# A change to a kernel

A Trainium2 kernel in raw Bass. Each change is traced through the code before it is run; then its result is given, and at the end why.

## The inputs

From the reference program:

~~~python
kernel_name = 'mk_seq_postln_d1_jaxref_r4_98ecc4'
~~~

The reference program's inputs, by name, type and shape:

~~~text
L0_attn_hidden: float32 [8, 512, 512]
L0_attn_time_decay: float32 [512]
L0_attn_time_first: float32 [512]
L0_attn_time_mix_key: float32 [1, 1, 512]
L0_attn_time_mix_value: float32 [1, 1, 512]
L0_attn_time_mix_receptance: float32 [1, 1, 512]
L0_attn_Wk: float32 [512, 512]
L0_attn_Wv: float32 [512, 512]
L0_attn_Wr: float32 [512, 512]
L0_attn_Wo: float32 [512, 512]
L0_ffn_router_w: float32 [8, 512]
L0_ffn_down_w: float32 [8, 16, 512]
L0_ffn_up_w: float32 [8, 512, 16]
~~~

## The kernel

This version passes the check below. Parts that the changes do not touch are left out, as marked.

~~~python
import math
from contextlib import ExitStack
import concourse.bass as bass
from concourse import mybir
F32 = mybir.dt.float32
F32R = mybir.dt.float32r
ALU = mybir.AluOpType
ACT = mybir.ActivationFunctionType
AX = mybir.AxisListType
NB, T, H = 8, 512, 512
C = H // 128
NT = T // 128
E, I = 8, 16
EI = E * I
HD = EI + E
U = NB * C
LAST = NB - 1
NEG = -1e38
EPS = 1e-5
NKT = 4
NRW = 7
CLIP = 22.0
E_CLIP = math.exp(-CLIP)
TABLES = "natural_log_exp_and_others"
def rwkv_moe_postln(nc, x, xt, vec, wk, wv, wr, wo, dr, up, tri, out):
    with ExitStack() as ctx:
        def sb(name, shape, dt=F32):
            return ctx.enter_context(nc.sbuf_tensor(name, shape, dt))
        def bank(name):
            return ctx.enter_context(nc.psum_tensor(name, [128, 512], F32))
        def sem(name):
            return ctx.enter_context(nc.semaphore(name))
        WKH, WKL = sb("WKH", [128, C, H], F32R), sb("WKL", [128, C, H], F32R)
        WVH, WVL = sb("WVH", [128, C, H], F32R), sb("WVL", [128, C, H], F32R)
        WRH, WRL = sb("WRH", [128, C, H], F32R), sb("WRL", [128, C, H], F32R)
        WOH, WOL = sb("WOH", [128, C, H], F32R), sb("WOL", [128, C, H], F32R)
        DR = sb("DR", [128, C, HD])
        UP = sb("UP", [128, H])
        IDN = sb("IDN", [128, 128])
        TRI = sb("TRI", [128, E * E])
        VEC = sb("VEC", [128, 5, C])
        CST = sb("CST", [128, 4, C])
        XT = sb("XT", [128, C, T + 1])
        XN = [sb(f"XN{i}", [128, NT, H]) for i in range(2)]
        D = sb("D", [128, C, T])
        KT = sb("KT", [128, NKT, T])
        KH, KL = sb("KH", [128, C, T], F32R), sb("KL", [128, C, T], F32R)
        VH, VL = sb("VH", [128, C, T], F32R), sb("VL", [128, C, T], F32R)
        RH, RL = sb("RH", [128, C, T], F32R), sb("RL", [128, C, T], F32R)
        M = sb("M", [128, T + 1])
        EX = sb("EX", [128, 2, T])
        NUM, DEN = sb("NUM", [128, T + 1]), sb("DEN", [128, T + 1])
        NU, DQ = sb("NU", [128, T]), sb("DQ", [128, T])
        JUNK = sb("JUNK", [128, T])
        RW = sb("RW", [128, NRW, T])
        TH, TL = sb("TH", [128, C, 128], F32R), sb("TL", [128, C, 128], F32R)
        X1T = sb("X1T", [128, C, T])
        HS = [sb(f"HS{i}", [128, NT, HD]) for i in range(2)]
        AGT = sb("AGT", [128, T])
        GS = sb("GS", [128, 3, NT * E])
        GM = sb("GM", [128, 3, NT])
        SUM1, SQ1, LV1, RS1, NM1 = (sb(n + "1", [128, 3 * NT]) for n in ("SUM", "SQ", "LV", "RS", "NM"))
        ST, MV = sb("ST", [128, 7, 6]), sb("MV", [128, 7, 2])
        SQ2, LV2, RS2 = (sb(n + "2", [128, 3 * NT]) for n in ("SQ", "LV", "RS"))
        SUMU, NMU, ZERO = sb("SUMU", [128, 1]), sb("NMU", [128, 1]), sb("ZERO", [128, 1])
        PK = [bank("PK0"), bank("PK1")]
        PV, PR = bank("PV"), bank("PR")
        PP, PH, PT, PU = bank("PP"), bank("PH"), bank("PT"), bank("PU")
        TD, NTD, CC, QB = (CST[:, i, :] for i in range(4))
        def full(b, which, c):
            if b == 0:
                flat = [h[:, :, :].rearrange("p n h -> p (n h)")[:, 0:T] for h in (DR, *HS)]
                return ((RW[:, 2, :], flat[0], JUNK[:, :], KT[:, 3, :]), [RW[:, 3 + i, :] for i in range(C)],
                        (AGT[:, :], UP[:, :], flat[1], flat[2]))[which][c]
            if which == 2:
                return D[:, c, :]
            return KT[:, (C * (2 * (b - 1) + which) + c) % NKT, :]
        def xn_at(t):
            b, n = divmod(t, NT)
            return XT[:, n, 1:T + 1] if b == LAST else XN[b % 2][:, n, :]
        def col(t):
            b, n = divmod(t, NT)
            i = NT * (2 if b == LAST else b % 2) + n
            return slice(i, i + 1)
        STEPS = [(b, 0, NT) for b in range(LAST)] + [(LAST, 0, NT // 2), (LAST, NT // 2, NT)]
        spare = EX[:, :, :].rearrange("p a t -> p (a t)")
        def step_of(t):
            b, n = divmod(t, NT)
            return b + (b == LAST and n >= NT // 2)
        class Part:
            def __init__(self, k):
                self.b, lo, hi = STEPS[k]
                self.tiles, self.n = range(NT * self.b + lo, NT * self.b + hi), hi - lo
                tail = self.b == LAST
                hs = spare[:, 0:NT * HD].rearrange("p (n h) -> p n h", n=NT) if tail else HS[self.b % 2]
                gs = spare[:, 640:736].rearrange("p (i e) -> p i e", i=3) if tail else GS
                gm = spare[:, 768:780].rearrange("p (i n) -> p i n", i=3) if tail else GM
                s1, s2, pairs = (M, DEN, NUM) if tail else (X1T[:, 0, :], X1T[:, 1, :], X1T[:, 1, :])
                self.s1, self.s2 = (a[:, EI * lo:EI * hi] for a in (s1, s2))
                self.gt, self.eq = (pairs[:, o + E * E * lo:o + E * E * hi] for o in (0, 256))
                self.hs = hs[:, lo:hi, :]
                self.gs = [gs[:, i, E * lo:E * hi] for i in range(3)]
                self.gm = [gm[:, i, lo:hi] for i in range(3)]
                self.agt = (DQ if tail else NU if k == LAST - 1 else AGT)[:, 128 * lo:128 * hi]
                self.turned_at = ((PK[0], PH)[lo // 2] if tail else PP if k == LAST - 1 else PU)[:, 0:128 * (hi - lo)]
            def tiled(self, a):
                return a.rearrange("p (n h) -> p n h", n=self.n)
        PARTS = [Part(k) for k in range(len(STEPS))]
        def tail_bank(t, *banks):
            return banks[t % NT][:, :]
        def projected_at(t):
            if t // NT == LAST:
                return tail_bank(t, PP, PT, PK[0], PH)
            return (PU if t // NT == LAST - 1 and t % 2 else PP)[:, :]
        def turned_at(t):
            return tail_bank(t, PK[1], PV, PK[1], PV) if t // NT == LAST else PT[:, :]
        def x1t_at(t):
            b, n = divmod(t, NT)
            if b == LAST:
                return D[:, :, 128 * n:128 * n + 128]
            if b == 0:
                return AGT[:, :].rearrange("p (c t) -> p c t", c=C)
            return X1T[:, 2 + t % 2, :].rearrange("p (c t) -> p c t", c=C)
        def hidden_at(t):
            return ((PR, PP)[t % 2] if t // NT == LAST else PH)[:, 0:HD]
        def up_at(t):
            if t // NT == LAST:
                return tail_bank(t, PT, PK[0], PK[1], PV)
            if t // NT == LAST - 1:
                return tail_bank(t, PV, PR, PP, PU)
            return tail_bank(t, PU, PT, PK[0], PU) if t // NT == LAST - 2 else PU[:, :]
        MEASURED = [NT * LAST + 1, NT * LAST + 2, NT * LAST + 3]
        MEASURED1 = [NT * LAST + 1, NT * LAST + 3]
        FINISHED = [NT * LAST + 1, NT * LAST + 3]
        def normalised(t):
            return t + 1 - sum(m <= t for m in FINISHED)
        def squared(t, measured):
            return t + 1 - sum(m <= t for m in measured)
        def hs_at(t):
            p = PARTS[step_of(t)]
            return p.hs[:, t - p.tiles[0], :]
        FIRST, SPLIT = NT, NT * (LAST - 1)
        def rw_at(u):
            b, c = divmod(u, C)
            return 2 * (C - 1) - c if b % 2 else c
        def half_at(b, c):
            return C - 1 - c if b % 2 else c
        def halved(t):
            return min(t, SPLIT) - FIRST
        def sems(names):
            return {n: sem("s_" + n) for n in names.split()}
        q = sems("vec ws00 ws01 ws02 ws10 ws11 ws12 ws20 ws21 ws22 wo dr up tri out0 out1 out2 out3 xt0 xt1 xt2 xt3 xn0 xn1 xn2 xn3 xm0 xm1 xm2 xm3 "
                 "wot woh wol th tl cm idn etd td cc hw lwk lwv lwr z0 d0 "
                 "d kt hi lo k v r kc vc rc m w rl eb ea eq den p num bb c e rr t g ln f rw "
                 "wo_ res st1 mv1 sq1 lv1 rs1 nm1 nrp tr x1t h hc gx gm gd gr gs gw gt ge gq ga gk gg "
                 "sa se sl sg sh agd agt agc up_ res2 st2 mv2 sq2 lv2 rs2 nrm2 fin upx upm upc")
        block = ctx.enter_context(nc.Block())
        SLOTS = range(U)
        def tiles_of(s):
            if s < C:
                return []
            if s < C * LAST:
                return [s - C]
            return list(range(NT * (LAST - 1), NT * LAST))[2 * (s - C * LAST):2 * (s - C * LAST) + 2]
        def batch(b):
            return 0 <= b < NB
        def gated(s):
            if s == U - 1:
                return LAST - 1
            return s // C - 2 if s % C == 1 and batch(s // C - 2) else None
        @block.sync
        def _(eng):
            def load_xt(b, c):
                if b:
                    eng.wait_ge(q["kt"], 3 * C * (b - 1) + 2 * C + c + 1)
                eng.dma_start(XT[:, c, 1:T + 1], xt[b, 128 * c:128 * c + 128, :]).then_inc(q[f"xt{c}"], 16)
            def load_xn(b, n):
                if b == LAST:
                    eng.wait_ge(q["kt"], 3 * C * NB)
                    eng.dma_start(XT[:, n, 1:T + 1], x[b, 128 * n:128 * n + 128, :]).then_inc(q[f"xt{n}"], 16)
                    return
                if b >= 2:
                    eng.wait_ge(q[f"out{n}"], 16 * (b - 1))
                eng.dma_start(XN[b % 2][:, n, :], x[b, 128 * n:128 * n + 128, :])\
                   .then_inc(q[f"x{'nm'[b % 2]}{n}"], 16)
            def store(b, n):
                if NT * b + n in FINISHED:
                    eng.wait_ge(q["fin"], FINISHED.index(NT * b + n) + 1)
                else:
                    eng.wait_ge(q["nrm2"], normalised(NT * b + n))
                eng.dma_start(out[b, 128 * n:128 * n + 128, :], xn_at(NT * b + n)).then_inc(q[f"out{n}"], 16)
            def load_w(dst, src, s, lo=0, hi=H):
                eng.dma_start(dst[:, :, lo:hi], src.rearrange("(c p) n -> p c n", p=128)[:, :, lo:hi])\
                   .then_inc(q[s], 16)
            eng.dma_start(VEC[:, :, :], vec).then_inc(q["vec"], 16)
            for c in range(C):
                load_xt(0, c)
            for i, (lo, hi) in enumerate(((0, 128), (128, 256), (256, H))):
                load_w(X1T, wk, f"ws0{i}", lo, hi)
                load_w(XN[0], wv, f"ws1{i}", lo, hi)
                load_w(XN[1], wr, f"ws2{i}", lo, hi)
            for c in range(C):
                load_xt(1, c)
            eng.dma_start(TRI[:, :], tri).then_inc(q["tri"], 16)
            eng.wait_ge(q["lwk"], 1)
            eng.wait_ge(q["k"], C)
            load_w(X1T, wo, "wo")
            load_w(DR, dr, "dr", 0, HD)
            eng.wait_ge(q["lwv"], C)
            eng.wait_ge(q["v"], C)
            for n in range(NT):
                load_xn(0, n)
            for c in range(C):
                load_xt(2, c)
            eng.wait_ge(q["lwr"], C)
            eng.wait_ge(q["r"], C)
            for n in range(NT):
                load_xn(1, n)
            eng.dma_start(UP[:, :], up).then_inc(q["up"], 16)
            for b in range(1, LAST):
                if b == LAST - 1:
                    eng.wait_ge(q["lo"], 3 * C * (LAST - 1) + 2 * C)
                    load_w(KT, wo, "wot")
                if b >= 2:
                    store(b - 2, 0)
                    load_xn(b, 0)
                for c in range(C):
                    if b + 2 <= LAST:
                        load_xt(b + 2, c)
                for n in range(1, NT if b >= 2 else 0):
                    store(b - 2, n)
                    load_xn(b, n)
            for n in range(NT):
                load_xn(LAST, n)
            for b in range(LAST - 2, NB):
                for n in range(NT):
                    store(b, n)
            for n in range(NT):
                eng.wait_ge(q[f"out{n}"], 16 * NB)
        @block.tensor
        def _(eng):
            def whole(dst, stage, u, which):
                o = slice(128 * u, 128 * u + 128)
                eng.wait_ge(q[f"ws{which}{min(u, 2)}"], 16)
                for c in range(C):
                    if u == 0:
                        eng.wait_ge(q["kt"], C * which + c + 1)
                    last = eng.matmul(dst[:, :], stage[:, c, o], full(0, which, c), start=(c == 0), stop=(c == C - 1))
                return last
            def split(dst, weights, high, low, u, which, freed):
                b, j = divmod(u, C)
                o = slice(128 * j, 128 * j + 128)
                wh, wl = weights
                first = j == 0
                if b == 1:
                    eng.wait_ge(q["hw"], which + 1)
                    eng.wait_ge(q[("lwk", "lwv", "lwr")[which]], j + 1 if which else 1)
                for c in range(C):
                    if first:
                        eng.wait_ge(q["hi"], C * (3 * (b - 1) + which) + c + 1)
                    eng.matmul(dst[:, :], wh[:, c, o], high[:, c, :], start=(c == 0), stop=False)
                    eng.matmul(dst[:, :], wl[:, c, o], high[:, c, :], start=False, stop=False)
                    if first:
                        eng.wait_ge(q["lo"], C * (3 * (b - 1) + which) + c + 1)
                    last = eng.matmul(dst[:, :], wh[:, c, o], low[:, c, :], start=False, stop=(c == C - 1))
                    if j == C - 1 and c < C - 1:
                        last.then_inc(q[freed], 1)
                return last
            def key(u):
                if u >= 2:
                    eng.wait_ge(q["num"], u - 1)
                last = split(PK[u % 2], (WKH, WKL), KH, KL, u, 0, "kc") if u >= C else whole(PK[u % 2], X1T, u, 0)
                last.then_inc(q["k"], 1)
            def value(u):
                eng.wait_ge(q["c"], u)
                last = split(PV, (WVH, WVL), VH, VL, u, 1, "vc") if u >= C else whole(PV, XN[0], u, 1)
                last.then_inc(q["v"], 1)
            def rec(u):
                eng.wait_ge(q["rw"], u)
                last = split(PR, (WRH, WRL), RH, RL, u, 2, "rc") if u >= C else whole(PR, XN[1], u, 2)
                last.then_inc(q["r"], 1)
            def projected(t, chunks):
                b, n = divmod(t, NT)
                for c in chunks:
                    last = eng.matmul(projected_at(t), RW[:, rw_at(C * b + c), 128 * n:128 * n + 128],
                                      (X1T if b == 0 else KT)[:, c, :], start=(c == 0), stop=(c == C - 1))
                return last
            def project(t):
                b, n = divmod(t, NT)
                if t == 0:
                    eng.wait_ge(q["wo"], 16)
                else:
                    eng.wait_ge(q["res"], t - (b == LAST - 1 and n == 1))
                if b == LAST - 1 and n == 1:
                    eng.wait_ge(q["res2"], NT * (LAST - 2))
                if FIRST <= t < SPLIT:
                    if t == FIRST:
                        eng.wait_ge(q["woh"], 1)
                        eng.wait_ge(q["wol"], 2)
                    eng.wait_ge(q["th"], halved(t + 1))
                    for c in range(C):
                        i = half_at(b, c)
                        eng.matmul(PP[:, :], TH[:, i, :], WOH[:, c, :], start=(c == 0), stop=False)
                        eng.matmul(PP[:, :], TH[:, i, :], WOL[:, c, :], start=False, stop=False)
                    eng.wait_ge(q["tl"], halved(t + 1))
                    for c in range(C):
                        last = eng.matmul(PP[:, :], TL[:, half_at(b, c), :], WOH[:, c, :], start=False, stop=(c == C - 1))
                    last.then_inc(q["wo_"], 1)
                    return
                if n == 0:
                    eng.wait_ge(q["rw"], C * (b + 1))
                if t == SPLIT:
                    eng.wait_ge(q["wot"], 16)
                projected(t, range(C)).then_inc(q["wo_"], 1)
            def project_most(t):
                n = t % NT
                eng.wait_ge(q["rw"], U - 1)
                if n == 0:
                    eng.wait_ge(q["res"], NT * LAST)
                elif n == 1:
                    eng.wait_ge(q["x1t"], NT * LAST)
                elif n == 2:
                    eng.wait_ge(q["num"], U - 1)
                else:
                    eng.wait_ge(q["hc"], NT * LAST)
                projected(t, range(C - 1))
            def project_rest(t):
                eng.wait_ge(q["rw"], U)
                projected(t, range(C - 1, C)).then_inc(q["wo_"], 1)
            def turn(t):
                b, n = divmod(t, NT)
                if t == 0:
                    eng.wait_ge(q["idn"], 1)
                elif b < LAST:
                    eng.wait_ge(q["x1t"], t)
                elif n == 0:
                    eng.wait_ge(q["num"], U)
                elif n == 1:
                    eng.wait_ge(q["c"], U)
# ... lines 340 to 363 left out
            def ffn_turn(k):
# ... lines 365 to 376 left out
                for n in range(p.n):
                    o = slice(128 * n, 128 * n + 128)
                    last = eng.transpose(p.turned_at[:, o], p.s2[:, o], IDN[:, :])
                last.then_inc(q["agt"], 1)
            def ffn_up(t):
                b, n = divmod(t, NT)
                k = step_of(t)
                o = 128 * (t - PARTS[k].tiles[0])
                if t == 0:
                    eng.wait_ge(q["upc"], 1)
                eng.wait_ge(q["agc"], k + 1)
                if b == LAST and n == 0:
                    eng.wait_ge(q["res2"], NT * (LAST - 2) + 2)
                elif b == LAST and n == NT - 1:
                    eng.wait_ge(q["res2"], NT * (LAST - 1) + 1)
                elif b == LAST - 1 and n == 0:
                    eng.wait_ge(q["x1t"], NT * LAST + 4)
                elif b == LAST - 1 and n < NT - 1:
                    eng.wait_ge(q["hc"], NT * LAST + 2 + n)
                elif b == LAST - 2 and 0 < n < NT - 1:
                    eng.wait_ge(q["res"], NT * LAST + 1 + n)
                elif LAST - 2 <= b < LAST and n:
                    eng.wait_ge(q["res2"], NT * (LAST - 2) + (1 if b == LAST - 2 else NT))
                elif b < LAST:
                    eng.wait_ge(q["res2"], t)
                eng.matmul(up_at(t), PARTS[k].agt[:, o:o + 128], UP[:, :],
                           start=True, stop=True).then_inc(q["up_"], 1)
            eng.wait_ge(q["z0"], 1)
            for _ in range(5):
                eng.matmul(PP[:, :], RW[:, 0, 0:128], RW[:, 0, :], start=True, stop=True)
            key(0)
            key(1)
            value(0)
            for s in SLOTS:
                b, j = divmod(s, C)
                t2, t3 = NT * (b - 2), NT * (b - 3)
                now, past = tiles_of(s), tiles_of(s - 1)
                if 0 < s < U - 1:
                    key(s + 1)
                if j == 0 and s == C * LAST:
                    for t in now[:1]:
                        project(t)
                if j == 0 and batch(b - 3) and s == C * LAST:
                    ffn_up(t3 + 3)
                rec(s)
                if j == 0 and batch(b - 3) and s < C * LAST:
                    ffn_up(t3 + 3)
                if j == 0 and s < C * LAST:
                    for t in now[:1]:
                        project(t)
                if j == 3 and s < U - 1 and batch(b - 2):
                    ffn_up(t2 + 1)
                if j == 2 and s < U - 2 and batch(b - 2):
                    ffn_turn(b - 2)
                for t in past[:1]:
                    turn(t)
                for t in now[:1] if j else []:
                    project(t)
                if j == 3 and s < U - 1 and batch(b - 2):
                    ffn_up(t2 + 2)
                if s < U - 1:
                    value(s + 1)
                for t in past[:1]:
                    hidden(t)
                for t in past[1:] if s < U - 1 else []:
                    turn(t)
                for t in now[1:]:
                    project(t)
                for t in past[1:] if s == U - 3 else []:
                    hidden(t)
                if s == U - 2:
                    ffn_turn(b - 2)
                if j == 2 and s < U - 2 and batch(b - 2):
                    ffn_up(t2)
            t5, t6, t7 = (NT * (LAST - i) for i in (2, 1, 0))
            hidden(t6 + 3)
# ... lines 453 to 459 left out
            ffn_turn(LAST - 1)
            ffn_up(t5)
            project_most(t7 + 3)
            project_rest(t7 + 3)
            turn(t7 + 1)
            hidden(t7)
            ffn_up(t5 + 1)
            turn(t7 + 2)
            hidden(t7 + 1)
            ffn_up(t5 + 2)
            turn(t7 + 3)
            hidden(t7 + 2)
            ffn_up(t5 + 3)
            hidden(t7 + 3)
            ffn_up(t6)
            ffn_turn(LAST)
            ffn_up(t6 + 1)
            ffn_up(t6 + 2)
            ffn_turn(LAST + 1)
            ffn_up(t6 + 3)
            for t in range(t7, NT * NB):
                ffn_up(t)
        @block.scalar
        def _(eng):
            eng.preload_act_table_set(TABLES)
            def act(s, *a, **k):
                eng.activation(*a, **k).then_inc(q[s], 1)
            def decay_gates(u):
                j, w, ex = u % C, PK[u % 2], EX
                eng.wait_ge(q["w"], u + 1)
                if u:
                    eng.wait_ge(q["num"], u)
                    eng.wait_ge(q["bb"], u)
                    eng.wait_ge(q["e"], u)
                if u == 0:
                    eng.wait_ge(q["cc"], 2)
                act("rl", ex[:, 0, :], w[:, :], ACT.Relu, scale=-1.0)
                act("rl", ex[:, 1, :], w[:, :], ACT.Relu, bias=QB[:, j:j + 1], scale=-1.0)
                act("rl", w[:, :], w[:, :], ACT.Relu)
            def decay_exps(u):
                w, ex = PK[u % 2], EX
                eng.wait_ge(q["rl"], 3 * u + 1)
                act("eb", ex[:, 0, :], ex[:, 0, :], ACT.Exp, scale=-1.0)
                eng.wait_ge(q["rl"], 3 * u + 3)
                act("ea", w[:, :], w[:, :], ACT.Exp, scale=-1.0)
                act("eq", ex[:, 1, :], ex[:, 1, :], ACT.Exp, bias=CLIP, scale=-1.0)
            def receptance(u):
                eng.wait_ge(q["r"], u + 1)
                act("rr", PR[:, :], PR[:, :], ACT.Relu, bias=CLIP)
                eng.wait_ge(q["rr"], u + 1)
                act("t", PR[:, :], PR[:, :], ACT.Exp, scale=-1.0)
            def log_g(u):
                eng.wait_ge(q["g"], u + 1)
                act("ln", PR[:, :], PR[:, :], ACT.Ln, scale=math.exp(CLIP))
            def factor(u):
                eng.wait_ge(q["ln"], u + 1)
                act("f", PR[:, :], PR[:, :], ACT.Exp, scale=-1.0)
            def highs(b, which, chunks=range(C)):
                high, done, freed = ((KH, "k", "kc"), (VH, "v", "vc"), (RH, "r", "rc"))[which]
                for c in chunks:
                    eng.wait_ge(q["kt"], C * (3 * b + which) + c + 1)
                    if b > 1 and c < C - 1:
                        eng.wait_ge(q[freed], (C - 1) * (b - 2) + c + 1)
                    elif b > 1:
                        eng.wait_ge(q[done], C * b)
                    act("hi", high[:, c, :], full(b, which, c), ACT.Copy)
# ... lines 526 to 531 left out
                    eng.wait_ge(q["res"], t + 1)
                    act("sq1", JUNK[:, :], xn_at(t), ACT.Square, bias=SUM1[:, col(t)], scale=-float(H),
                        accum_out=SQ1[:, col(t)])
                    eng.wait_ge(q["sq1"], squared(t, MEASURED1))
                    act("lv1", LV1[:, col(t)], SQ1[:, col(t)], ACT.Ln, bias=EPS, scale=float(H) ** -3)
                eng.wait_ge(q["lv1"], t + 1)
                act("rs1", RS1[:, col(t)], LV1[:, col(t)], ACT.Exp, scale=-0.5)
            def spread2(t, n=1):
                cols = slice(col(t).start, col(t).start + n)
                if t in MEASURED:
                    i = MEASURED.index(t)
                    eng.wait_ge(q["mv2"], i + n)
                    eng.activation(LV2[:, cols], MV[:, i:i + n, 1], ACT.Ln, bias=EPS).then_inc(q["lv2"], n)
                else:
                    for u in range(t, t + n):
                        eng.wait_ge(q["res2"], u + 1)
                        act("sq2", JUNK[:, :] if u == t else KT[:, 0, :], xn_at(u), ACT.Square, accum_out=SQ2[:, col(u)])
                    eng.wait_ge(q["sq2"], squared(t + n - 1, MEASURED))
                    eng.activation(LV2[:, cols], SQ2[:, cols], ACT.Ln, bias=EPS, scale=1.0 / H).then_inc(q["lv2"], n)
                eng.wait_ge(q["lv2"], t + n)
                eng.activation(RS2[:, cols], LV2[:, cols], ACT.Exp, scale=-0.5).then_inc(q["rs2"], n)
            def turned(t):
                eng.wait_ge(q["tr"], t + 1)
                if t == NT * LAST:
                    eng.wait_ge(q["lo"], 3 * C * LAST)
                elif t == FIRST:
                    eng.wait_ge(q["wol"], 2)
                elif t and t < FIRST:
                    eng.wait_ge(q["h"], t)
                elif FIRST + 2 <= t < NT * LAST:
                    eng.wait_ge(q["h"], t - 1)
                act("x1t", x1t_at(t), turned_at(t).rearrange("p (c t) -> p c t", c=C), ACT.Copy)
            def halve(t):
                b, n = divmod(t, NT)
                eng.wait_ge(q["rw"], C * (b + 1))
                eng.wait_ge(q["wo_"], t)
                i = NRW - C if b % 2 else 0
                act("th", TH[:, :, :], RW[:, i:i + C, 128 * n:128 * n + 128], ACT.Copy)
            def hidden_copy(t):
                eng.wait_ge(q["h"], t + 1)
                act("hc", hs_at(t), hidden_at(t), ACT.Copy)
            def ffn_in(k):
                p = PARTS[k]
                eng.wait_ge(q["hc"], p.tiles[-1] + 1)
                eng.wait_ge(q["agd"], min(k, LAST))
                act("sa", p.tiled(p.s1), p.hs[:, :, 0:EI], ACT.Relu, bias=CLIP)
                eng.wait_ge(q["gd"], k + 1)
                act("gx", p.gs[0], p.gs[0], ACT.Exp)
                eng.wait_ge(q["sa"], k + 1)
                act("se", p.s1, p.s1, ACT.Exp, scale=-1.0)
                eng.wait_ge(q["se"], k + 1)
                act("sl", p.s1, p.s1, ACT.Ln, bias=1.0, scale=math.exp(CLIP))
                eng.wait_ge(q["sl"], k + 1)
                act("sg", p.s1, p.s1, ACT.Exp, scale=-1.0)
            def ffn_out(k):
                p = PARTS[k]
                eng.wait_ge(q["agt"], k + 1)
                if k < LAST - 1:
                    eng.wait_ge(q["up_"], NT * k)
                elif k == LAST - 1:
                    eng.wait_ge(q["rw"], U)
                act("agc", p.agt, p.turned_at, ACT.Copy)
            eng.wait_ge(q["vec"], 16)
            act("etd", NTD, VEC[:, 0, :], ACT.Exp)
            def high_weights(i):
                stage, high = ((X1T, WKH), (XN[0], WVH), (XN[1], WRH))[i]
                for n in range(3):
                    eng.wait_ge(q[f"ws{i}{n}"], 16)
                act("hw", high[:, :, :], stage[:, :, :], ACT.Copy)
            decay_gates(0)
            decay_exps(0)
            high_weights(0)
            high_weights(1)
            for s in SLOTS:
                b, j = divmod(s, C)
                t2, t3 = NT * (b - 2), NT * (b - 3)
                now, past = tiles_of(s), tiles_of(s - 1)
                k = gated(s)
                for t in past[1:]:
                    spread(t)
                if j == 0 and batch(b - 3):
                    spread2(t3 + 2)
                if j == 3 and s < U - 1 and batch(b - 2):
                    spread2(t2)
                if j == 2 and batch(b + 1):
                    highs(b + 1, 0)
                if j == 3 and batch(b + 1):
                    highs(b + 1, 1)
                if k is not None and s < U - 1:
                    ffn_in(k)
                if j == 2 and s < U - 2 and batch(b - 2):
                    ffn_out(b - 2)
                receptance(s)
                if s == U - 1:
                    hidden_copy(NT * LAST - 1)
                for t in past[:1]:
                    turned(t)
                if j == 3 and b and batch(b + 1):
                    highs(b + 1, 2, range(2))
                if 2 * C <= s < C * LAST:
                    log_g(s)
                    factor(s)
                if s < U - 1:
                    decay_gates(s + 1)
                if not 2 * C <= s < C * LAST:
                    log_g(s)
                    factor(s)
                if j == 3 and b and batch(b + 1):
                    highs(b + 1, 2, range(2, C))
                for t in past[1:]:
                    turned(t)
                if s < U - 1:
                    decay_exps(s + 1)
                if s == 0:
                    high_weights(2)
                for t in now[:1] if j == 3 and b < LAST - 1 else []:
                    halve(t + 1)
                for t in past[:1]:
                    hidden_copy(t)
                if j == 3 and s < U - 1 and batch(b - 2):
                    spread2(t2 + 1)
                for t in now[:1]:
                    spread(t)
                for t in now[:1] if j < 3 and 1 < b < LAST else []:
                    halve(t + 1)
                if s == C:
                    eng.wait_ge(q["wo"], 16)
                    act("woh", WOH[:, :, :], X1T[:, :, :], ACT.Copy)
                if j == 0 and batch(b - 3):
                    spread2(t3 + 3)
                if s == 3:
                    highs(1, 2)
                if s == 2 * C:
                    eng.wait_ge(q["up"], 16)
# ... lines 666 to 698 left out
        def _(eng):
            def scan_max(u):
                j = u % C
                eng.wait_ge(q["k"], u + 1)
                eng.wait_ge(q["w"], u)
                eng.tensor_tensor_scan(M[:, 1:T + 1], TD[:, j:j + 1].to_broadcast([128, T]), PK[u % 2][:, :], NEG,
                                       ALU.add, ALU.max).then_inc(q["m"], 1)
            def lead(u):
                j, pk = u % C, PK[u % 2]
                eng.wait_ge(q["m"], u + 1)
                eng.scalar_tensor_tensor(out=pk[:, :], in0=pk[:, :], scalar=NTD[:, j:j + 1],
                                         in1=M[:, 0:T], op0=ALU.add, op1=ALU.subtract).then_inc(q["w"], 1)
            def scan_den(u):
                eng.wait_ge(q["eb"], u + 1)
                eng.wait_ge(q["ea"], u + 1)
                eng.wait_ge(q["e"], u)
                eng.tensor_tensor_scan(DEN[:, 1:T + 1], PK[u % 2][:, :], EX[:, 0, :], 0.0, ALU.mult, ALU.add)\
                   .then_inc(q["den"], 1)
            def value_kept(u):
                b = EX[:, 0, :]
                eng.wait_ge(q["v"], u + 1)
                eng.wait_ge(q["den"], u + 1)
                eng.tensor_tensor(b, b, PV[:, :], ALU.mult).then_inc(q["p"], 1)
            def value_now(u):
                eng.wait_ge(q["eq"], u + 1)
                eng.wait_ge(q["p"], u + 1)
                eng.tensor_tensor(PV[:, :], EX[:, 1, :], PV[:, :], ALU.mult).then_inc(q["bb"], 1)
            def scan_num(u):
                eng.wait_ge(q["p"], u + 1)
                eng.wait_ge(q["c"], u)
                eng.tensor_tensor_scan(NUM[:, 1:T + 1], PK[u % 2][:, :], EX[:, 0, :], 0.0, ALU.mult, ALU.add)\
                   .then_inc(q["num"], 1)
            def numerator(u):
                eng.wait_ge(q["num"], u + 1)
                eng.wait_ge(q["bb"], u + 1)
                eng.wait_ge(q["rw"], u)
                eng.tensor_tensor(NU[:, :], NUM[:, 0:T], PV[:, :], ALU.add).then_inc(q["c"], 1)
            def gate(u):
                eng.wait_ge(q["e"], u + 1)
                eng.wait_ge(q["t"], u + 1)
                eng.scalar_tensor_tensor(out=PR[:, :], in0=PR[:, :], scalar=E_CLIP, in1=DQ[:, :],
                                         op0=ALU.add, op1=ALU.mult).then_inc(q["g"], 1)
            def weigh(u):
                eng.wait_ge(q["f"], u + 1)
                eng.wait_ge(q["c"], u + 1)
                if u >= NRW:
                    over = NT * ((u - NRW) // C + 1)
                    if FIRST < over <= SPLIT:
                        eng.wait_ge(q["tl"], halved(over))
                    else:
                        eng.wait_ge(q["wo_"], over)
                eng.tensor_tensor(RW[:, rw_at(u), :], NU[:, :], PR[:, :], ALU.mult).then_inc(q["rw"], 1)
            def mix(b, which, c):
                if b:
                    eng.wait_ge(q["d"], C // 2 + C * (b - 1) + c + 1)
                else:
                    eng.wait_ge(q["d0" if c % 2 else "d"], c // 2 + 1)
                if b and which < 2:
                    i = C * (2 * (b - 1) + which) + c
                    if i >= NKT:
                        eng.wait_ge(q["lo"], C * (3 * ((i - NKT) // (2 * C))) + (i - NKT) % (2 * C) + 1)
                if b == 1 and which == 0 and c == 3:
                    eng.wait_ge(q["k"], C)
                eng.scalar_tensor_tensor(out=full(b, which, c), in0=D[:, c, :], scalar=VEC[:, 2 + which, c:c + 1],
                                         in1=XT[:, c, 0:T], op0=ALU.mult, op1=ALU.add).then_inc(q["kt"], 1)
            def mixes(b, which, *chunks):
                if batch(b):
                    for c in chunks:
                        mix(b, which, c)
            def residual(t):
                b, n = divmod(t, NT)
                if b == LAST:
                    eng.wait_ge(q[f"xt{n}"], 16 * (NB + 1))
                else:
                    eng.wait_ge(q[f"x{'nm'[b % 2]}{n}"], 16 * (b // 2 + 1))
                eng.wait_ge(q["wo_"], t + 1)
                eng.scalar_tensor_tensor(out=xn_at(t), in0=projected_at(t), scalar=1.0, in1=xn_at(t), op0=ALU.mult,
                                         op1=ALU.add, accum_out=SUM1[:, col(t)]).then_inc(q["res"], 1)
            def residual2(t):
                eng.wait_ge(q["up_"], t + 1)
                eng.tensor_tensor(xn_at(t), up_at(t), xn_at(t), ALU.add).then_inc(q["res2"], 1)
            def moments(t):
                i = MEASURED1.index(t)
                eng.wait_ge(q["res"], t + 1)
                eng.bn_stats(ST[:, 5 + i, :], xn_at(t)).then_inc(q["st1"], 1)
                eng.wait_ge(q["st1"], i + 1)
                eng.bn_aggr(MV[:, 5 + i, :], ST[:, 5 + i, :]).then_inc(q["mv1"], 1)
            def finish(t):
                eng.wait_ge(q["rs2"], t + 1)
                eng.tensor_scalar(xn_at(t), xn_at(t), RS2[:, col(t)], None, ALU.mult).then_inc(q["fin"], 1)
            def moments2(t):
                i = MEASURED.index(t)
                eng.wait_ge(q["res2"], t + 1)
                eng.bn_stats(ST[:, i, :], xn_at(t)).then_inc(q["st2"], 1)
                eng.wait_ge(q["st2"], i + 1)
                eng.bn_aggr(MV[:, i, :], ST[:, i, :]).then_inc(q["mv2"], 1)
            def over(a, n):
                return a.unsqueeze(2).to_broadcast([128, n, E])
            def gate_scores(k):
                p = PARTS[k]
                eng.wait_ge(q["hc"], p.tiles[-1] + 1)
                eng.tensor_reduce(p.gm[0], p.hs[:, :, EI:HD], AX.X, ALU.max).then_inc(q["gm"], 1)
                eng.wait_ge(q["gm"], k + 1)
                eng.tensor_tensor(p.tiled(p.gs[0]), p.hs[:, :, EI:HD], over(p.gm[0], p.n), ALU.subtract)\
                   .then_inc(q["gd"], 1)
            def gate_top(k):
                p = PARTS[k]
                def pick(i):
                    return p.hs[:, :, EI:HD].unsqueeze(i).to_broadcast([128, p.n, E, E])
# ... lines 808 to 833 left out
            def silu(k):
                p = PARTS[k]
                eng.wait_ge(q["sg"], k + 1)
                eng.tensor_tensor(p.tiled(p.s1), p.tiled(p.s1), p.hs[:, :, 0:EI], ALU.mult).then_inc(q["sh"], 1)
                eng.wait_ge(q["sh"], k + 1)
                eng.wait_ge(q["gg"], k + 1)
                a, o = (s.rearrange("p (n i) -> p n i", i=I) for s in (p.s1, p.s2))
                eng.tensor_tensor(o, a, p.gs[2].unsqueeze(2).to_broadcast([128, p.n * E, I]), ALU.mult)\
                   .then_inc(q["agd"], 1)
            eng.memset(RW[:, 0, :], 0.0).then_inc(q["z0"], 1)
            eng.memset(M[:, 0:1], NEG).then_inc(q["z0"], 1)
            eng.memset(DEN[:, 0:1], 0.0).then_inc(q["z0"], 1)
            eng.memset(NUM[:, 0:1], 0.0).then_inc(q["z0"], 1)
            eng.wait_ge(q["z0"], 4)
            eng.wait_ge(q["etd"], 1)
            eng.tensor_scalar(TD, NTD, -1.0, None, ALU.mult).then_inc(q["td"], 1)
            eng.wait_ge(q["td"], 1)
            eng.tensor_tensor(CC, TD, VEC[:, 1, :], ALU.add).then_inc(q["cc"], 1)
            eng.wait_ge(q["cc"], 1)
            eng.tensor_scalar(QB, CC, -1.0, CLIP, ALU.mult, ALU.add).then_inc(q["cc"], 1)
            def difference(c):
                eng.wait_ge(q[f"xt{c}"], 16)
                if c == 1:
                    eng.wait_ge(q["cm"], 1)
                eng.tensor_tensor(D[:, c, :], XT[:, c, 1:T + 1], XT[:, c, 0:T], ALU.subtract).then_inc(q["d0"], 1)
            def low_weights():
                eng.wait_ge(q["hw"], 1)
                eng.tensor_tensor(WKL[:, :, :], X1T[:, :, :], WKH[:, :, :].bitcast(F32), ALU.subtract)\
                   .then_inc(q["lwk"], 1)
            difference(1)
            mixes(0, 0, 0, 1)
# ... lines 865 to 871 left out
            for s in SLOTS:
                b, j = divmod(s, C)
                t2, t3 = NT * (b - 2), NT * (b - 3)
                now, past = tiles_of(s), tiles_of(s - 1)
                k = gated(s)
                scan_den(s)
# ... lines 878 to 881 left out
                for t in past[1:]:
                    residual(t)
                if j == 0 and batch(b - 3):
                    residual2(t3 + 3)
                if j == 3 and s < U - 1 and batch(b - 2):
                    residual2(t2 + 1)
                if j == 1 and b:
                    mixes(b + 1, 0, 3)
                if 2 * C <= s < C * LAST:
                    gate(s)
                if s < U - 1:
                    scan_max(s + 1)
                    lead(s + 1)
                if k is not None and s < U - 1:
                    gate_top(k)
                if s == 2:
                    mixes(1, 0, 3)
                if j == 2 and b:
                    mixes(b + 1, 1, 0, 1)
                if j == 3 and b:
                    mixes(b + 1, 2, 0, 1)
                if not 2 * C <= s < C * LAST:
                    gate(s)
                if s == 1:
                    mixes(1, 0, 0, 1, 2)
                if j == 2:
                    mixes(b + 1, 1, *((2,) if b else (0, 1)))
                if j == 3:
                    mixes(b + 1, 2, *((2,) if b else (0, 1, 2)))
                if s == U - 1:
                    gate_scores(LAST - 1)
                if s == 0:
                    low_weights()
                weigh(s)
                for t in now[:1]:
                    residual(t)
                if j == 0 and b:
                    mixes(b + 1, 0, 0, 1, 2)
                if j == 2:
                    mixes(b + 1, 1, *((3,) if b else (2, 3)))
                    if s < U - 2 and batch(b - 2):
                        residual2(t2)
                if j == 3:
                    mixes(b + 1, 2, 3)
                    if s < U - 1 and batch(b - 2):
                        residual2(t2 + 2)
                if k is not None and s < U - 1:
                    silu(k)
                if s < U - 2 and gated(s + 1) is not None:
                    gate_scores(gated(s + 1))
            t5, t6, t7 = (NT * (LAST - i) for i in (2, 1, 0))
            gate_top(LAST - 1)
            residual(t7)
            silu(LAST - 1)
            residual(t7 + 1)
            moments(t7 + 1)
            residual(t7 + 2)
            residual2(t5)
            residual(t7 + 3)
            moments(t7 + 3)
# ... lines 942 to 962 left out
        def _(eng):
            def difference(b, c):
                if b == 0 and c == 0:
                    eng.wait_ge(q["cm"], 1)
                eng.wait_ge(q[f"xt{c}"], 16 * (b + 1))
                if b >= 2:
                    eng.wait_ge(q["lo"], 3 * C * (b - 2) + 2 * C + c + 1)
                eng.tensor_tensor(D[:, c, :], XT[:, c, 1:T + 1], XT[:, c, 0:T], ALU.subtract).then_inc(q["d"], 1)
            def lows(b, which, chunks=range(C)):
                hi, lo = ((KH, KL), (VH, VL), (RH, RL))[which]
                for c in chunks:
                    eng.wait_ge(q["hi"], C * (3 * (b - 1) + which) + c + 1)
                    eng.tensor_tensor(lo[:, c, :], full(b, which, c), hi[:, c, :].bitcast(F32), ALU.subtract)\
                       .then_inc(q["lo"], 1)
            def low_of_tile(t):
                b, n = divmod(t, NT)
                eng.wait_ge(q["th"], halved(t + 1))
                if t > FIRST:
                    eng.wait_ge(q["wo_"], t)
                i = NRW - C if b % 2 else 0
                eng.tensor_tensor(TL[:, :, :], RW[:, i:i + C, 128 * n:128 * n + 128], TH[:, :, :].bitcast(F32),
                                  ALU.subtract).then_inc(q["tl"], 1)
            def denominator(u):
                eng.wait_ge(q["den"], u + 1)
                eng.wait_ge(q["eq"], u + 1)
                eng.wait_ge(q["g"], u)
                eng.tensor_tensor(DQ[:, :], DEN[:, 0:T], EX[:, 1, :], ALU.add).then_inc(q["e"], 1)
            def normalise(t):
                i = MEASURED1.index(t) if t in MEASURED1 else None
                total, scale = (SUM1[:, col(t)], -1.0 / H) if i is None else (MV[:, 5 + i, 0:1], -1.0)
                eng.wait_ge(q["rs1"], t + 1)
                eng.tensor_scalar(NM1[:, col(t)], total, RS1[:, col(t)], scale, ALU.mult, ALU.mult)\
                   .then_inc(q["nm1"], 1)
                eng.wait_ge(q["nm1"], t + 1)
                eng.tensor_scalar(xn_at(t), xn_at(t), RS1[:, col(t)], NM1[:, col(t)], ALU.mult, ALU.add)\
                   .then_inc(q["nrp"], 1)
            def normalise2(t):
                eng.wait_ge(q["rs2"], t + 1)
                eng.tensor_scalar(xn_at(t), xn_at(t), RS2[:, col(t)], ZERO[:, :], ALU.mult, ALU.add)\
                   .then_inc(q["nrm2"], 1)
            eng.memset(XT[:, :, 0:1], 0.0).then_inc(q["cm"], 1)
            eng.memset(IDN[:, :], 0.0).then_inc(q["cm"], 1)
            eng.memset(ZERO[:, :], 0.0).then_inc(q["cm"], 1)
            eng.wait_ge(q["cm"], 3)
            eng.affine_select(out=IDN[:, :], in_=IDN[:, :], compare_op=ALU.not_equal, fill=1.0, base=0,
                              pattern=[[-1, 128]], channel_multiplier=1).then_inc(q["idn"], 1)
            difference(0, 0)
            difference(0, 2)
            def low_weights(i, *blocks):
                stage, high, low, done = ((XN[0], WVH, WVL, "lwv"), (XN[1], WRH, WRL, "lwr"))[i - 1]
                eng.wait_ge(q["hw"], i + 1)
                for j in blocks:
                    o = slice(128 * j, 128 * j + 128)
                    eng.tensor_tensor(low[:, :, o], stage[:, :, o], high[:, :, o].bitcast(F32), ALU.subtract)\
                       .then_inc(q[done], 1)
            for s in SLOTS:
                b, j = divmod(s, C)
                t2, t3 = NT * (b - 2), NT * (b - 3)
                now, past = tiles_of(s), tiles_of(s - 1)
                denominator(s)
                for t in past[1:]:
                    normalise(t)
                if C <= s < 2 * C - 1:
                    low_weights(2, s - C + 1)
                if j == 0 and batch(b + 1):
                    for c in range(C):
                        difference(b + 1, c)
                if s == 1:
                    low_weights(1, *range(C))
                if j == 0 and batch(b - 3):
                    normalise2(t3 + 2)
                if j == 2 and batch(b + 1):
                    lows(b + 1, 0)
                if j == 3 and batch(b + 1):
                    lows(b + 1, 1)
                if s == 3:
                    low_weights(2, 0)
                if j == 3 and batch(b - 2) and s < U - 1:
                    normalise2(t2)
                if j == 3 and batch(b + 1):
                    lows(b + 1, 2)
                for t in now[:1] if j == 3 and b < LAST - 1 else []:
                    low_of_tile(t + 1)
                for t in now[:1]:
                    normalise(t)
                for t in now[:1] if j < 3 and 1 < b < LAST else []:
                    low_of_tile(t + 1)
                if s in (C + 1, C + 2):
                    eng.wait_ge(q["woh"], 1)
                    o = slice(2 * j - 2, 2 * j)
                    eng.tensor_tensor(WOL[:, o, :], X1T[:, o, :], WOH[:, o, :].bitcast(F32), ALU.subtract)\
                       .then_inc(q["wol"], 1)
                if j == 0 and batch(b - 3):
                    normalise2(t3 + 3)
                if j == 3 and batch(b - 2) and s < U - 1:
                    normalise2(t2 + 1)
                if s == 2 * C:
                    eng.wait_ge(q["upx"], 1)
                    eng.tensor_scalar(NMU[:, :], SUMU[:, :], -1.0 / H, None, ALU.mult).then_inc(q["upm"], 1)
                    eng.wait_ge(q["upm"], 1)
                    eng.tensor_scalar(UP[:, :], UP[:, :], NMU[:, :], None, ALU.add).then_inc(q["upc"], 1)
            t5, t6, t7 = (NT * (LAST - i) for i in (2, 1, 0))
            for n in range(NT - 1):
                normalise(t7 + n)
            normalise2(t5)
            normalise(t7 + 3)
            for t in range(t5 + 1, NT * NB):
                if t not in FINISHED:
                    normalise2(t)
def kernel(L0_attn_hidden, L0_attn_time_decay, L0_attn_time_first, L0_attn_time_mix_key,
           L0_attn_time_mix_value, L0_attn_time_mix_receptance, L0_attn_Wk, L0_attn_Wv, L0_attn_Wr,
           L0_attn_Wo, L0_ffn_router_w, L0_ffn_down_w, L0_ffn_up_w):
    import numpy as np
    import concourse.bacc as bacc
    from concourse.bass_utils import run_bass_kernel_spmd
    x = np.ascontiguousarray(L0_attn_hidden)
    rows = [np.asarray(a).reshape(C, 128) for a in
# ... lines 1080 to 1082 left out
    arrays = {
# ... lines 1084 to 1088 left out
        "wr": np.ascontiguousarray(L0_attn_Wr),
        "wo": np.ascontiguousarray(L0_attn_Wo),
        "dr": np.ascontiguousarray(np.concatenate([down, np.asarray(L0_ffn_router_w)]).T),
        "up": np.ascontiguousarray(np.asarray(L0_ffn_up_w).transpose(0, 2, 1).reshape(EI, H)),
# ... lines 1093 to 1095 left out
    args = [nc.dram_tensor("in_" + n, a.shape, mybir.dt.from_np(a.dtype), kind="ExternalInput").ap()
            for n, a in arrays.items()]
    out = nc.dram_tensor("out_0", (NB, T, H), F32, kind="ExternalOutput").ap()
# ... lines 1099 to 1102 left out
~~~

## The check

Each version is built for the chip and then run in the instruction-level simulator with its race detector on. The run must end, and the outputs must be finite and agree with the reference within bounds. A version can fail by a data race, a semaphore race, a deadlock, NaN or inf, wrong values, a read of memory that it has not written, or a refusal by the build. The simulator fills memory that was never written with NaN and refuses most reads of bytes that still belong to an earlier tile.

## Change 1, to the kernel above

~~~diff
--- before.py
+++ after.py
@@ -150,7 +150,7 @@
         def sems(names):
             return {n: sem("s_" + n) for n in names.split()}
         q = sems("vec ws00 ws01 ws02 ws10 ws11 ws12 ws20 ws21 ws22 wo dr up tri out0 out1 out2 out3 xt0 xt1 xt2 xt3 xn0 xn1 xn2 xn3 xm0 xm1 xm2 xm3 "
-                 "wot woh wol th tl cm idn etd td cc hw lwk lwv lwr z0 d0 "
+                 "wot woh wol wol1 th tl cm idn etd td cc hw lwk lwv lwr z0 d0 "
                  "d kt hi lo k v r kc vc rc m w rl eb ea eq den p num bb c e rr t g ln f rw "
                  "wo_ res st1 mv1 sq1 lv1 rs1 nm1 nrp tr x1t h hc gx gm gd gr gs gw gt ge gq ga gk gg "
                  "sa se sl sg sh agd agt agc up_ res2 st2 mv2 sq2 lv2 rs2 nrm2 fin upx upm upc")
@@ -219,8 +219,9 @@
             eng.dma_start(UP[:, :], up).then_inc(q["up"], 16)
             for b in range(1, LAST):
                 if b == LAST - 1:
-                    eng.wait_ge(q["lo"], 3 * C * (LAST - 1) + 2 * C)
-                    load_w(KT, wo, "wot")
+                    for c in range(C):
+                        eng.wait_ge(q["lo"], 3 * C * (LAST - 1) + C + c + 1)
+                        eng.dma_start(KT[:, c, :], wo[128 * c:128 * c + 128, :]).then_inc(q["wot"], 16)
                 if b >= 2:
                     store(b - 2, 0)
                     load_xn(b, 0)
@@ -296,7 +297,8 @@
                 if FIRST <= t < SPLIT:
                     if t == FIRST:
                         eng.wait_ge(q["woh"], 1)
-                        eng.wait_ge(q["wol"], 2)
+                        eng.wait_ge(q["wol"], 1)
+                        eng.wait_ge(q["wol1"], 1)
                     eng.wait_ge(q["th"], halved(t + 1))
                     for c in range(C):
                         i = half_at(b, c)
@@ -310,7 +312,7 @@
                 if n == 0:
                     eng.wait_ge(q["rw"], C * (b + 1))
                 if t == SPLIT:
-                    eng.wait_ge(q["wot"], 16)
+                    eng.wait_ge(q["wot"], 16 * C)
                 projected(t, range(C)).then_inc(q["wo_"], 1)
             def project_most(t):
                 n = t % NT
@@ -413,7 +415,7 @@
                 now, past = tiles_of(s), tiles_of(s - 1)
                 if 0 < s < U - 1:
                     key(s + 1)
-                if j == 0 and s == C * LAST:
+                if 0:
                     for t in now[:1]:
                         project(t)
                 if j == 0 and batch(b - 3) and s == C * LAST:
@@ -555,7 +557,8 @@
                 if t == NT * LAST:
                     eng.wait_ge(q["lo"], 3 * C * LAST)
                 elif t == FIRST:
-                    eng.wait_ge(q["wol"], 2)
+                    eng.wait_ge(q["wol"], 1)
+                    eng.wait_ge(q["wol1"], 1)
                 elif t and t < FIRST:
                     eng.wait_ge(q["h"], t)
                 elif FIRST + 2 <= t < NT * LAST:
@@ -614,7 +617,7 @@
                 if j == 3 and s < U - 1 and batch(b - 2):
                     spread2(t2)
                 if j == 2 and batch(b + 1):
-                    highs(b + 1, 0)
+                    highs(b + 1, 0, range(C if b else C - 1))
                 if j == 3 and batch(b + 1):
                     highs(b + 1, 1)
                 if k is not None and s < U - 1:
@@ -633,6 +636,8 @@
                     factor(s)
                 if s < U - 1:
                     decay_gates(s + 1)
+                if s == 2:
+                    highs(1, 0, range(C - 1, C))
                 if not 2 * C <= s < C * LAST:
                     log_g(s)
                     factor(s)
@@ -912,6 +917,10 @@
                     gate_scores(LAST - 1)
                 if s == 0:
                     low_weights()
+                if s == C + 1:
+                    eng.wait_ge(q["woh"], 1)
+                    eng.tensor_tensor(WOL[:, 2:4, :], X1T[:, 2:4, :], WOH[:, 2:4, :].bitcast(F32), ALU.subtract)\
+                       .then_inc(q["wol1"], 1)
                 weigh(s)
                 for t in now[:1]:
                     residual(t)
@@ -1047,10 +1056,9 @@
                     normalise(t)
                 for t in now[:1] if j < 3 and 1 < b < LAST else []:
                     low_of_tile(t + 1)
-                if s in (C + 1, C + 2):
+                if s == C + 1:
                     eng.wait_ge(q["woh"], 1)
-                    o = slice(2 * j - 2, 2 * j)
-                    eng.tensor_tensor(WOL[:, o, :], X1T[:, o, :], WOH[:, o, :].bitcast(F32), ALU.subtract)\
+                    eng.tensor_tensor(WOL[:, 0:2, :], X1T[:, 0:2, :], WOH[:, 0:2, :].bitcast(F32), ALU.subtract)\
                        .then_inc(q["wol"], 1)
                 if j == 0 and batch(b - 3):
                     normalise2(t3 + 3)
~~~

### Trace

1. Hunks in order:
- Semaphore list: adds `wol1`.
- Sync, b == LAST-1: one wo load into KT becomes four, one per KT[:, c, :], each +16 on `wot`, behind finer `lo` waits.
- PE `project`, t == FIRST: waits `wol` >= 1 and `wol1` >= 1.
- PE `project`, t == SPLIT: waits `wot` >= 64.
- PE slot loop: the guard of `project` at s == C*LAST becomes `if 0:`.
- ACT `turned`: the FIRST branch waits `wol` and `wol1`.
- ACT: chunk 3 of `highs(1, 0)` moves behind `decay_gates(3)` in slot 2.
- DVE, s == 5: a new subtract writes WOL[:, 2:4], +1 on `wol1`.
- Pool: WOL[:, 0:2] only, in slot 5; the slot 6 piece is gone.

2. KT reload. Does each DMA wait for the readers of its chunk? With b = 7, `full` gives KT[(4*(12+which)+c) % 4] = KT[c] for both which = 0 and 1. The lows of which 1 raise `lo` to 4*19+c+1 = 77+c. The new wait is 72+4+c+1 = 77+c, and each low waits for the matching `hi`, so the ACT read is over too. Rows 128c to 128c+127 of wo form the same layout as "(c p) n -> p c n". Four DMAs give 64 = 16*C, and only the full total is awaited. The waits top out at 80, the old constant. The load side closes.

3. WOL halves. DVE writes 2:4 and Pool 0:2, disjoint, both after `woh` >= 1. ACT issues `woh` in slot 4 after waiting `wo` >= 16, and nothing before it needs DVE slot 5. SBUF float32 inputs and an F32R output match the form of `low_weights`, and all operands start at partition 0. PE reads WOL first in project(4), behind both semaphores.

4. Who overwrites X1T after the new DVE read? `ffn_in(0)` runs in ACT slot 9, ahead of turned(4), so the wait in `turned` does not cover it. In slot 8, however, ACT runs halve(5), which waits `wo_` >= 5. That is project(4), which waited for `wol` and `wol1`. Both reads are therefore finished, by halve's `eng.wait_ge(q["wo_"], t)`.

5. Moved `highs(1, 0)` chunk. Slot 2 now does chunks 0 to 2, receptance(2), decay_gates(3), then chunk 3 with `kt` >= 16. DVE produces that through mixes(1,0,3), issued after lead(3) and before gate(2), while mix's `k` >= 4 comes from key(3) in PE slot 2. decay_gates(3) needs `w` >= 4 from lead(3) and no KH. log_g(2) follows on ACT, and gate(2) comes after the mix on DVE. `hi` still counts 1, 2, 3, 4 in chunk order, so the lows on Pool keep their meaning. No cycle arises.

6. The `if 0:` hunk. Is project(24) issued elsewhere? C*LAST = 28, and tiles_of(28) = [24..27][0:2] = [24, 25]. At s = 28, j = 0:
- `if j == 0 and s < C * LAST` is false.
- `for t in now[:1] if j else []` is empty.
- `for t in now[1:]` yields 25.

Slot 29 has now = [26, 27]. No printed call issues project(24). The removed call was the only one.

7. Which waits left with it? For t == SPLIT = 24 they were `rw` >= 28, `wot` and `res` >= 24. The `rw` wait is also made by rec(28), earlier in slot 28. project(25) waits `res` >= 25-1 = 24 and `res2` >= 20, then skips both the n == 0 and the t == SPLIT branches. `projected(25)` reads `KT[:, c, :]` for c = 0..3, because b = 6 is not 0.

8. Does anything else order the wot DMAs before that read? `wot` is awaited only under t == SPLIT in the printed code. `res` >= 24 covers residual(23), batch 5, whose x load was issued before the wot loads. `res2` >= 20 also concerns earlier batches. key(29) and rec(28) rest on `hi`, `lo`, `num` and `rw`, none of which follows the completion of those DMAs. On the sync queue, issue does not imply landing: the Trainium skill's DMA page says that only the full completion count shows that data has landed. The KT writes and the PE reads in project(25) are therefore unordered on every schedule. Timing may let the bytes land first, but no edge requires it.

9. What comes after? project(0) to project(23) give `wo_` = 24, and project(25) makes it 25. residual(24) waits `wo_` >= 25 and passes, though it reads PP while project(25) wrote PU. It adds a stale product to tile 24. residual(25), in DVE slot 29, waits `wo_` >= 26.

10. Slot 29 on PE: `project(26)` takes the general branch, `res` >= 26. `res` is 25 after residual(24), and the 26th increment is residual(25), which waits for `wo_` = 26, that is for project(26) itself. PE and DVE then wait on each other for ever. The lines left out of `turn` are passed before this, and they cannot supply a `wo_` increment for tile 24 without breaking the earlier count. So a hang is also certain, provided the run gets beyond slot 28.

11. Ranking. The stale PP value sits in tile 24, but no output check is reached. The cyclic wait is fixed in slot 29. The unguarded KT read lies one slot earlier: project(25) must execute to release residual(24), so it always precedes the hang. A race detector that follows semaphore ordering should meet the KT conflict between the `wot` DMAs and project(25) first. The deadlock is the alternative if the detector lets that access by. The other hunks close. The forecast is a data race on KT.

Verdict before the run: it fails with a data race (chance of passing: 2 in 100).

### Result

The version failed with a data race.

~~~text
RaceCondition: Single-core race (core 0)
READ(KT) without proper synchronization with prior op WRITE(KT) that updates s_wot to 16, but this READ only waited on s_wot >= 0. The prior op is SDMA packets on HWDGE queue of SP (qSPDynamicHW) engines 0,1,2,3,4,5,6,7,8,9,10,11,12,13,14,15 (#86 on engine 0).
Prior Instruction I-205 :  SP DMACopy wait:S[s_lo]>=77 out=[dt.float32@KT_set:[[2048, 128], [1, 512]]] in=[dt.float32@in_wo_set:[[512, 128], [1, 512]]] queue=qSPDynamicHW mode=Copy oob_is_err=True cce_op=AluOpType.bypass single_packet=False ant_dge_precooked=True  update:S[s_wot]+=16
Current Instruction I-2252 :  PE Matmult wait:S[s_res2]>=20 out=[dt.float32@PU_set:[[512, 128], [1, 512]]] in=[dt.float32@KT_set:[[2048, 128], [1, 512]], dt.float32@RW_set+128:[[3584, 128], [1, 128]]] start_tensor_calc=True stop_tensor_calc=False tile_size=(128, 128) tile_position=(0, 0) 
~~~

## Trying a fix

Steps 6 to 8 found this. I-2252 is the PE read of KT in project(25), with `s_res2` >= 20; I-205 is the first chunk reload, raising `s_wot` to 16. A repair must issue project(24) first, with its wait for 64; the guard's old place does so.

~~~diff
--- before.py
+++ after.py
@@ -416,5 +416,5 @@
                 if 0 < s < U - 1:
                     key(s + 1)
-                if 0:
+                if j == 0 and s == C * LAST:
                     for t in now[:1]:
                         project(t)
~~~

project(24) again waits for `wot` >= 64, the sum of all four chunk loads, before PE reads KT. Its `wo_` increment restores the counts that residual(24) and project(26) expect. The chunk reload, the WOL halves and the moved chunk of `highs(1, 0)` stay. Their waits close in the printed code, and the main risk is a later conflict on X1T or KT in a left-out line, hidden until now. Chance of passing: 93 in 100.

The patched version passed the check.

The pass confirms that the restored guard closes the race and lets the run end; the patched version was not run on a chip. It cures the fault by issuing `project(24)` with its wait. It gives up one line of the change, the dropped early call. The later guard `if j == 0 and s < C * LAST:`, widened to take in slot 28, may be another place. The other hunks passed together, and none was tested alone.

## Why change 1 failed

The deciding rule is that a DMA's data has landed only once its full completion count has arrived; the message applies it, and the Trainium skill's DMA page states it. Before the change, `project(24)` made that wait on PE, and queue order carried it to `project(25)`. A chip has no such edge either. There `project(25)` could read bytes of KT that do not yet hold wo: the DMAs wait for lows that Pool issues in slot 27, only one slot before the read.

The trace in hindsight. The forecast was right. Steps 6, 7 and 8 decided it, and they hold. Step 2's "only the full total is awaited" describes a line that the failing version never executes, and step 8 supplies that.

The second fault, the hang of step 10, holds by the counts but was not run. Step 10 leans slightly on the left-out part of `turn`. The result settles that the race is met first. The patched version keeps the chunked reload and the WOL and `highs` hunks and passes, which agrees with steps 2 to 5 that they close.

To carry over. When a guarded call is switched off in an unrolled schedule, evaluate every remaining guard at that slot to see whether its tile is still issued. Then list the waits inside the lost call that later calls on the same engine relied on, a DMA completion wait above all.
